# A change to a kernel

A Trainium2 kernel in raw Bass. Each change is traced through the code before it is run; then its result is given, and at the end why.

## The inputs

From the reference program:

~~~python
kernel_name = 'mk_recurrent_d1_jaxref_r4_a3bbb2'
~~~

The reference program's inputs, by name, type and shape:

~~~text
L0_attn_hidden_states: float32 [4, 1024, 512]
L0_attn_Wq: float32 [512, 2048]
L0_attn_Wk: float32 [512, 2048]
L0_attn_Wv: float32 [512, 2048]
L0_attn_Wb: float32 [512, 16]
L0_attn_bb: float32 [16]
L0_attn_Wg: float32 [512, 2048]
L0_attn_Wo: float32 [2048, 512]
L0_attn_qconv_w: float32 [2048, 4]
L0_attn_qconv_b: float32 [2048]
L0_attn_kconv_w: float32 [2048, 4]
L0_attn_kconv_b: float32 [2048]
L0_attn_qn_w: float32 [128]
L0_attn_qn_b: float32 [128]
L0_attn_kn_w: float32 [128]
L0_attn_kn_b: float32 [128]
L0_ffn_w_r: float32 [512]
L0_ffn_b_r: float32 []
L0_ffn_w1: float32 [512, 2048]
L0_ffn_b1: float32 [2048]
L0_ffn_w2: float32 [2048, 512]
L0_ffn_b2: float32 [512]
~~~

## The kernel

This version passes the check below. Parts that the changes do not touch are left out, as marked.

~~~python
from contextlib import ExitStack
import numpy as np
import concourse.bass as bass
from concourse import mybir
ALU = mybir.AluOpType
ACT = mybir.ActivationFunctionType
F32 = mybir.dt.float32
F32R = mybir.dt.float32r
I32 = mybir.dt.int32
P = 128
EPS = 1e-5
BANK = 512
class Shapes:
    def __init__(self, x, wq, wb, qn_w, w1):
        self.B, self.L, self.D = x.shape
# ... lines 16 to 19 left out
        self.KC = self.D // P
        self.NC = self.L // P
        self.HALVES = self.L // BANK
        self.SEL = self.L // 2
        self.ST = self.SEL // P
        self.N = self.B * self.H
        self.BLK = self.F // P
# ... lines 27 to 29 left out
def after(eng, sem, n):
    if isinstance(n, int) and n <= 0:
        return
    eng.wait_ge(sem, n)
# ... lines 34 to 40 left out
def row(ap, n):
    return ap[n] if isinstance(n, int) else ap[bass.ds(n, 1)].squeeze(0)
def stage_tokens(nc, s, a, scratch, keep):
    B, L, D, H, KC, NC = s.B, s.L, s.D, s.H, s.KC, s.NC
    ROUTER = 32
    with ExitStack() as ctx:
        def sb(name, shape, dt=F32):
            return ctx.enter_context(nc.sbuf_tensor("tk_" + name, shape, dt))
        def two(name, shape, dt=F32):
            return [sb(f"{name}{i}", shape, dt) for i in range(2)]
        def sem(name):
            return ctx.enter_context(nc.semaphore("tk_" + name))
# ... lines 53 to 78 left out
        S = {n: sem(n) for n in names.split()}
        x_loaded = [[sem(f"x_loaded{i}_{half}") for half in range(2)] for i in range(2)]
        w_recurrence, w_loaded = keep["w_raw"], keep["w_loaded"]
        x_rows = a["x"].rearrange("b (c p) d -> b p c d", p=P)
# ... lines 83 to 87 left out
        def _(sp):
            def load_x(par, b):
                for half in range(2):
                    chunks = slice(half * NC // 2, (half + 1) * NC // 2)
                    sp.dma_start(x_in[par][:, chunks], x_rows[b][:, chunks]).then_inc(x_loaded[par][half], 16)
            with nc.allow_non_contiguous_dma("small constants"):
                load_x(0, B - 1)
                sp.dma_start(w_raw[:, :, 0:H], a["wb"].rearrange("(k p) h -> p k h", p=P)).then_inc(S["consts_loaded"], 16)
                sp.dma_start(w_raw[:, :, ROUTER:ROUTER + 1], a["w_r"].rearrange("(k p o) -> p k o", p=P, o=1)
                             ).then_inc(S["consts_loaded"], 16)
                sp.dma_start(bias[0:H], a["bb"].rearrange("(h o) -> h o", o=1)).then_inc(S["consts_loaded"], 16)
                sp.dma_start(bias[ROUTER:ROUTER + 1], a["b_r"].rearrange("(h o) -> h o", o=1)
                             ).then_inc(S["consts_loaded"], 16)
                load_x(1, B - 2)
            for n, b, par in sequences:
# ... lines 103 to 105 left out
                elif b == 1:
                    for i in range(2):
                        for j, name in enumerate(("wq", "wk", "wv")):
                            sp.dma_start(w_recurrence[i][:, j], a[name].rearrange("(k p) n -> p k n", p=P)[:, :, i * P:(i + 1) * P]
                                         ).then_inc(w_loaded[i], 16)
# ... lines 111 to 121 left out
            for stored in ("score_stored", "decay_stored", "cum_stored"):
                sp.wait_ge(S[stored], 16 * B)
            for stored in ("hi_stored", "lo_stored"):
                sp.wait_ge(S[stored], 16 * (B - 1))
        @block.gpsimd
        def _(pool):
            nc.gpsimd.memset(minus_half[:], -0.5).then_inc(S["consts_set"], 1)
            nc.gpsimd.memset(w_hi[:].bitcast(F32), 0.0).then_inc(S["consts_set"], 1)
            nc.gpsimd.memset(w_lo[:].bitcast(F32), 0.0).then_inc(S["consts_set"], 1)
            nc.gpsimd.memset(keep["ident"][:], 0.0).then_inc(S["consts_set"], 1)
            nc.gpsimd.memset(inside[:], 1.0).then_inc(S["consts_set"], 1)
            pool.wait_ge(S["consts_set"], 5)
            nc.gpsimd.affine_select(out=keep["ident"][:], in_=keep["ident"][:], compare_op=ALU.not_equal,
                                    fill=1.0, base=0, pattern=[[-1, P]], channel_multiplier=1
                                    ).then_inc(S["consts_set"], 1)
            nc.gpsimd.memset(inside[:].rearrange("h (c t) -> h c t", t=P)[:, :, 0:1], 0.0).then_inc(S["consts_set"], 1)
# ... lines 138 to 140 left out
            pool.wait_ge(w_loaded[0], 16 * 3)
# ... lines 142 to 146 left out
        def _(act):
            act.wait_ge(S["consts_loaded"], 64)
            act.wait_ge(S["consts_set"], 3)
# ... lines 150 to 152 left out
            def normalise(n, par):
                act.wait_ge(S["shift_done"], n + 1)
                act.wait_ge(S["rstd_done"], n + 1)
                after(act, S["t_done"], KC * n)
                for c in range(NC):
                    last = nc.scalar.activation(xn[:, c], x_in[par][:, c], ACT.Identity,
                                                bias=shift[par][:, c:c + 1], scale=rstd[par][:, c:c + 1])
                last.then_inc(S["xn_done"], 1)
# ... lines 161 to 176 left out
        def _(dve):
# ... lines 178 to 207 left out
            dve.wait_ge(S["consts_set"], 7)
            for n, b, par in sequences:
# ... lines 210 to 222 left out
                nc.vector.tensor_tensor(decay[:], one_minus[:], inside[:], ALU.mult).then_inc(S["decay_done"], 1)
# ... lines 224 to 230 left out
                nc.vector.tensor_copy(keep["beta_steps"][:, :, b * H:(b + 1) * H], ps_tok[:]).then_inc(S["tok_done"], 1)
        @block.tensor
        def _(pe):
            pe.wait_ge(S["consts_set"], 6)
            for n, b, par in sequences:
# ... lines 236 to 247 left out
                for half in range(s.HALVES):
                    cols = slice(half * BANK, (half + 1) * BANK)
                    for k in range(KC):
                        nc.tensor.matmul(ps_gate[:, cols], w_hi[:, k], xt_hi[:, k, cols], start=k == 0, stop=False)
                        nc.tensor.matmul(ps_gate[:, cols], w_hi[:, k], xt_lo[:, k, cols], start=False, stop=False)
                        last = nc.tensor.matmul(ps_gate[:, cols], w_lo[:, k], xt_hi[:, k, cols],
                                                start=False, stop=k == KC - 1)
                last.then_inc(S["gate_mm"], 1)
                pe.wait_ge(S["beta_done"], n + 1)
                after(pe, S["tok_done"], n)
# ... lines 258 to 263 stand in the diff
        self.nc, self.s, self.keep = nc, s, keep
        self.x = a["x"].rearrange("b l d -> (b l) d")
        self.ids = sb("ids", [P, s.B, s.ST], I32)
        self.x_rows = sb("x_rows", [P, s.ST, s.D])
# ... lines 268 to 273 left out
        names = "ids_loaded minus_half_set x_loaded x_kept stats_done mean_done var_done rstd_done shift_done xn_done"
        self.S = {n: ctx.enter_context(nc.semaphore("kept_" + n)) for n in names.split()}
    def load_ids(self, sp, scratch):
        s = self.s
        rows = scratch["ids"].rearrange("(b h p t) o -> h p b (t o)", p=P, t=s.ST, h=s.L // s.SEL)[0]
        sp.dma_start(self.ids[:], rows).then_inc(self.S["ids_loaded"], 16)
# ... lines 280 to 291 left out
        nc, s, S = self.nc, self.s, self.S
# ... lines 293 to 312 left out
                                     ).then_inc(self.S["rstd_done"], 1)
    def shifts(self, dve, b):
        dve.wait_ge(self.S["rstd_done"], b + 1)
# ... lines 316 to 326 stand in the diff
    B, L, H, KC, NC, N = s.B, s.L, s.H, s.KC, s.NC, s.N
    TAPS = a["qconv_w"].shape[1]
    PAD = TAPS - 1
    LAG_B, LAG_C, LAG_D = 1, 2, 3
    PEELED_PAIRS = 2
    PAIRS = N // 2
    PPS = s.PAIRS_PER_SEQ
    with ExitStack() as ctx:
        def sb(name, shape, dt=F32):
            return ctx.enter_context(nc.sbuf_tensor("rc_" + name, shape, dt))
        def two(name, shape, dt=F32):
            return [sb(f"{name}{i}", shape, dt) for i in range(2)]
        def sem(name):
            return ctx.enter_context(nc.semaphore("rc_" + name))
        ident = keep["ident"]
        xt_hi, xt_lo = keep["xt_hi"], keep["xt_lo"]
# ... lines 343 to 350 stand in the diff
        k_cm = two("k_cm", [P, L])
        k_state = two("k_state", [P, NC, P])
        v_beta = two("v_beta", [P, NC, P])
        decay_all = two("decay_all", [P, L])
        cum_all = two("cum_all", [P, L])
        dmat = two("dmat", [P, NC, P])
# ... lines 357 to 359 left out
        o_sb = two("o_sb", [P, NC, P])
# ... lines 361 to 374 left out
        ps_proj = ctx.enter_context(nc.psum_tensor("rc_ps_proj", [P, 2, L], F32))
        ps_work = ctx.enter_context(nc.psum_tensor("rc_ps_work", [P, 2, L], F32))
        names = """consts_loaded consts_set v_half
            q_projected k_projected v_projected q_raw k_raw q_tap k_tap q_conv k_conv q_silu k_silu v_copied
            q_turned k_turned q_tok k_tok stats_q stats_k small_done rstd_done shift_done q_normed k_normed
# ... lines 380 to 382 left out
        S = {n: sem(n) for n in names.split()}
        S["w_split"], w_loaded = keep["w_split"], keep["w_loaded"]
        xt_loaded = [sem(f"xt_loaded{i}") for i in range(2)]
# ... lines 386 to 392 stand in the diff
        o_rows = scratch["o"].rearrange("(c p) n -> p c n", p=P)
        W_PARTS, CONV_PARTS = 3, 4
        class At:
            def __init__(self, u, par, lag=0):
# ... lines 397 to 399 left out
                self.live = not isinstance(self.i, int) or 0 <= self.i < N
        def after_step(eng, name, i, per=1, part=None):
            if isinstance(i, int):
# ... lines 403 to 405 left out
            eng.wait_ge(S[name], per * i + (per if part is None else part))
        def after_pair(eng, semaphore, pair, per=16):
            if isinstance(pair, int) and pair < 0:
                return
            eng.wait_ge(semaphore, per * pair + per)
# ... lines 411 to 423 left out
        def _(sp):
            def load_weights(pair, head):
                for par in range(2):
                    after(sp, S["w_split"], 2 * (2 * pair + par - 1))
                    for j in range(W_PARTS):
                        sp.dma_start(w_raw[par][:, j], w_views[j][:, :, bass.ds((head + par) * P, P)]
                                     ).then_inc(w_loaded[par], 16)
# ... lines 431 to 443 left out
            with nc.allow_non_contiguous_dma("per-channel constants"):
                for half in range(s.HALVES):
                    sp.sem_inc(xt_loaded[half], 32)
                for j in range(2):
                    for n, name in enumerate((("qn_w", "qn_b"), ("kn_w", "kn_b"))[j]):
                        sp.dma_start(norm[:, j, n:n + 1], a[name].rearrange("(n o) -> n o", o=1)
                                     ).then_inc(S["consts_loaded"], 16)
                sp.dma_start(score_tok[:], scratch["score"].rearrange("b (c p) -> p (b c)", p=P)
                             ).then_inc(S["consts_loaded"], 16)
                load_constants(0, 0, 0)
                with sp.Fori(0, B - 1) as b:
# ... lines 455 to 458 left out
                    for half in range(s.HALVES):
                        cols = slice(half * BANK, (half + 1) * BANK)
                        sp.wait_ge(S[("v_half", "v_projected")[half]], b * H + H)
                        for part, name in ((xt_hi, "xt_hi"), (xt_lo, "xt_lo")):
                            sp.dma_start(part[:, :, cols].bitcast(F32), row(scratch[name], b + 1)[:, :, cols]
                                         ).then_inc(xt_loaded[half], 16)
                    load_constants((b + 1) * PPS, 0, b + 1)
# ... lines 466 to 471 stand in the diff
        def _(pool):
            nc.gpsimd.memset(minus_half[:], -0.5).then_inc(S["consts_set"], 1)
            nc.gpsimd.memset(raw[0][:, 0:PAD], 0.0).then_inc(S["consts_set"], 1)
            nc.gpsimd.memset(raw[1][:, 0:PAD], 0.0).then_inc(S["consts_set"], 1)
            for c in range(NC):
                last = nc.gpsimd.tensor_copy(chunk_ident[:, c], ident[:])
            last.then_inc(S["consts_set"], 1)
            nc.gpsimd.iota(token_row[:], pattern=[[1, L]], base=0, channel_multiplier=0,
                           allow_small_or_imprecise_dtypes=True).then_inc(S["consts_set"], 1)
            nc.gpsimd.iota(token_col[:], pattern=[[0, B], [P, NC]], base=0, channel_multiplier=1,
                           allow_small_or_imprecise_dtypes=True).then_inc(S["consts_set"], 1)
            nc.gpsimd.iota(first_slot[:], pattern=[[L, B], [0, NC]], base=0, channel_multiplier=0,
                           allow_small_or_imprecise_dtypes=True).then_inc(S["consts_set"], 1)
# ... lines 485 to 492 left out
            def step(u, par):
                B_, D_, nxt = At(u, par, LAG_B), At(u, par, LAG_D), At(u, par, -1)
# ... lines 495 to 528 left out
            pool.wait_ge(S["scattered"], 16 * PAIRS)
        @block.scalar
        def _(act):
            act.wait_ge(S["consts_loaded"], 16 * 5)
            act.wait_ge(S["consts_set"], 7)
# ... lines 534 to 542 left out
            def step(u, par):
                A_, B_, C_, D_ = (At(u, par, lag) for lag in (0, LAG_B, LAG_C, LAG_D))
                proj_of = lambda pos: ps_proj[:, (par + pos) % 2]
                def ready(j, name_in, name_out, out):
# ... lines 547 to 552 left out
                    nc.scalar.activation(out[:], work(par, j), ACT.Identity,
                                         bias=norm[:, j, 1:2], scale=norm[:, j, 0:1]).then_inc(S[name_out], 1)
                def own_raw(j):
                    n = "qk"[j]
                    after_step(act, n + "_projected", A_.i)
                    after_step(act, n + "_conv", A_.i - 1, PAD)
                    nc.scalar.activation(raw[j][:, PAD:], proj_of(j), ACT.Copy).then_inc(S[n + "_raw"], 1)
                def tap(j):
                    n = "qk"[j]
# ... lines 562 to 568 stand in the diff
                    n = "qk"[j]
                    after_step(act, n + "_turned", B_.i)
                    after_step(act, n + "_back", B_.i - 1)
                    nc.scalar.activation(tok[j][:], work(par, 2 + j), ACT.Copy).then_inc(S[n + "_tok"], 1)
# ... lines 573 to 579 stand in the diff
                    silu(0)
                if A_.live:
                    own_raw(0)
                if C_.live:
                    ready(1, "k_back", "k_ready", k_cm[C_.par])
                if B_.live:
# ... lines 586 to 598 left out
                if A_.live:
                    after_step(act, "v_projected", A_.i)
                    after_step(act, "v_turned", A_.i - 2)
                    nc.scalar.activation(v_cm[par][:], proj_of(2), ACT.Copy).then_inc(S["v_copied"], 1)
                if D_.live:
# ... lines 604 to 607 left out
                    act.dma_start(o_rows[:, :, bass.ds(D_.i * P, P)], o_sb[D_.par][:]).then_inc(o_stored[D_.par], 16)
                if B_.live:
                    after_step(act, "rstd_done", B_.i)
                    after_step(act, "shift_done", B_.i)
                    for c in range(NC):
                        last = nc.scalar.activation(tok[1][:, c], tok[1][:, c], ACT.Identity,
                                                    bias=small[:, 7, 1, c:c + 1], scale=small[:, 6, 1, c:c + 1])
                    last.then_inc(S["k_normed"], 1)
# ... lines 616 to 623 stand in the diff
            dve.wait_ge(S["consts_set"], 7)
            def work(par, pos):
                return ps_work[:, (par + pos) % 2]
            def chunks(ap):
                return ap.rearrange("p (c t) -> p c t", t=P)
            def step(u, par):
                A_, B_, C_, D_ = (At(u, par, lag) for lag in (0, LAG_B, LAG_C, LAG_D))
                def convolve(j):
                    n = "qk"[j]
                    after_step(dve, n + "_raw", B_.i)
                    after_step(dve, n + "_tap", B_.i)
# ... lines 635 to 642 stand in the diff
                    after_step(dve, n + "_tok", B_.i)
                    for c in range(NC):
                        last = nc.vector.bn_stats(stats[:, j, c], tok[j][:, c])
                    last.then_inc(S["stats_" + n], 1)
                def variance():
                    m_even, q_even, m_odd, q_odd = (stats[:, :, :, n] for n in (1, 2, 4, 5))
                    after_step(dve, "stats_q", B_.i)
                    after_step(dve, "stats_k", B_.i)
                    after_step(dve, "q_normed", B_.i - 1)
                    after_step(dve, "k_normed", B_.i - 1)
# ... lines 653 to 664 left out
                def normalise():
                    after_step(dve, "rstd_done", B_.i)
                    nc.vector.scalar_tensor_tensor(out=small[:, 7], in0=small[:, 0], scalar=-0.5, in1=small[:, 6],
                                                   op0=ALU.mult, op1=ALU.mult).then_inc(S["shift_done"], 1)
                    after_step(dve, "shift_done", B_.i)
                    for c in range(NC):
                        last = nc.vector.tensor_scalar(tok[0][:, c], tok[0][:, c], small[:, 6, 0, c:c + 1],
                                                       small[:, 7, 0, c:c + 1], ALU.mult, ALU.add)
                    last.then_inc(S["q_normed"], 1)
# ... lines 674 to 676 left out
                if C_.live:
                    after_pair(dve, decay_loaded[C_.par], C_.pair)
                    after_step(dve, "scores_done", C_.i - 2)
                    nc.vector.tensor_tensor_scan(dmat[C_.par][:].rearrange("p c t -> p (c t)"), decay_all[C_.par][:],
                                                 chunk_ident[:].rearrange("p c t -> p (c t)"), 0.0,
                                                 ALU.mult, ALU.add).then_inc(S["dmat_done"], 1)
# ... lines 683 to 714 left out
                if C_.live:
# ... lines 716 to 718 left out
                    gate = keep["beta_steps"][:, :, bass.ds(C_.i, 1)].to_broadcast([P, NC, P])
# ... lines 720 to 723 left out
            def ranks(u):
# ... lines 725 to 740 left out
                nc.vector.tensor_scalar(token_id[:], token_col[:, bass.ds(u, 1)], 1.0, first_slot[:, bass.ds(u, 1)],
                                        ALU.mult, ALU.add).then_inc(S["id_done"], 1)
# ... lines 743 to 745 left out
        def _(pe):
# ... lines 747 to 752 left out
            def step(u, par):
                A_, B_, C_, D_ = (At(u, par, lag) for lag in (0, LAG_B, LAG_C, LAG_D))
                def project(pos, half):
# ... lines 756 to 763 left out
                    if pos == 0:
                        pe.wait_ge(xt_loaded[half], (A_.i // H) * 32 + 32)
                    out = ps_proj[:, (par + pos) % 2, half * BANK:(half + 1) * BANK]
                    cols = slice(half * BANK, (half + 1) * BANK)
                    for k in range(KC):
                        hi, lo = w_hi[par][:, pos, k], w_lo[par][:, pos, k]
# ... lines 770 to 788 left out
                if B_.live:
                    after_step(pe, "q_silu", B_.i)
                    after_step(pe, "q_ready", C_.i)
                    turn(work(par, 2), lambda c: act_cm[0][:, c * P:(c + 1) * P]).then_inc(S["q_turned"], 1)
                if A_.live:
                    project(1, 0)
                if B_.live:
                    after_step(pe, "k_silu", B_.i)
                    after_step(pe, "k_ready", C_.i)
                    turn(work(par, 3), lambda c: act_cm[1][:, c * P:(c + 1) * P]).then_inc(S["k_turned"], 1)
# ... lines 799 to 833 left out
                if D_.live:
# ... lines 835 to 837 left out
                    for c in range(NC):
                        out = work(par, 8)[:, c * P:(c + 1) * P]
                        last = nc.tensor.matmul(out, scores[:, c], v_beta[D_.par][:, c], start=True, stop=c == 0)
                        if c:
# ... lines 842 to 848 stand in the diff
    tag = "gt_" if gated else "ff_"
    GROUP = 4
    GROUPS = BLK // GROUP
    WIDE = GROUP * P
    with ExitStack() as ctx:
        def sb(name, shape, dt=F32):
            return ctx.enter_context(nc.sbuf_tensor(tag + name, shape, dt))
        def two(name, shape, dt=F32):
            return [sb(f"{name}{i}", shape, dt) for i in range(2)]
        def sem(name):
            return ctx.enter_context(nc.semaphore(tag + name))
        ident = keep["ident"]
        up_hi = sb("up_hi", [P, GROUPS, KC, WIDE], F32R)
# ... lines 862 to 869 stand in the diff
        wide_hi = two("wide_hi", [P, SEL], F32R)
        wide_lo = two("wide_lo", [P, SEL], F32R)
# ... lines 872 to 879 stand in the diff
            result = sb("result", [P, ST, D])
            ids_f = sb("ids_f", [P, B, ST])
            seq_shift = sb("seq_shift", [P, B, ST])
            o_ids_f = sb("o_ids_f", [P, B, ST])
        ps_up = ctx.enter_context(nc.psum_tensor(tag + "ps_up", [P, 2, SEL], F32))
        ps_turn = ctx.enter_context(nc.psum_tensor(tag + "ps_turn", [P, 2, SEL], F32))
        ps_out = ctx.enter_context(nc.psum_tensor(tag + "ps_out", [P, ST, D], F32))
        names = """consts_loaded w_hi_done w_lo_done x_turned x_hi_done x_lo_done
            up_mm wide_done wide_hi_done wide_lo_done down_mm stored"""
# ... lines 889 to 903 stand in the diff
            return isinstance(b, int) and b == B - 1
# ... lines 905 to 940 stand in the diff
                    sp.dma_start(x_rows[:], row(kept_x, b)).then_inc(S["x_loaded"], 16)
                peeled(sp, 1, B, sequence)
            if not gated:
# ... lines 944 to 950 stand in the diff
            def gather(out, source, index):
                return nc.gpsimd.indirect_dma_start(out=out, out_offset=None, in_=source,
                                                    in_offset=bass.IndirectOffsetOnAxis(ap=index, axis=0))
            def gather_o(b, g):
                if b or g > 1:
                    pool.wait_ge(S["o_turned"], BLK * b + GROUP * (g - 1))
                into = o_rows[g % 2] if gated else keep["o_rows"]
                for t in range(ST):
                    gather(into[:, t], scratch["o"].rearrange("l (g w) -> (l g) w", w=WIDE),
                           o_ids[:, g, b, t:t + 1]).then_inc(o_gathered[g % 2], 16)
            def scatter(b):
# ... lines 962 to 964 left out
                for t in range(ST):
                    nc.gpsimd.indirect_dma_start(
                        out=a["out"].rearrange("b l d -> (b l) d"),
                        out_offset=bass.IndirectOffsetOnAxis(ap=ids[:, b, t:t + 1], axis=0),
                        in_=x_rows[:, t], in_offset=None).then_inc(S["stored"], 16)
            if gated:
                for b in range(B):
                    if b:
                        gather_o(b, 0)
                    gather_o(b, 1)
                    if b:
                        scatter(b - 1)
# ... lines 977 to 979 left out
                pool.wait_ge(S["stored"], 16 * ST * B)
            else:
                nc.gpsimd.iota(seq_shift[:], pattern=[[-(L * B - 1) * GROUPS, B], [0, ST]], base=0,
                               channel_multiplier=0, allow_small_or_imprecise_dtypes=True
                               ).then_inc(S["seq_shift_set"], 1)
# ... lines 985 to 996 stand in the diff
                after(act, S["up_mm"], BLK * b)
                for k in range(KC):
                    act.wait_ge(S["x_turned"], KC * b + k + 1)
                    nc.scalar.activation(xt_hi[:, k], ps_turn[:, k % 2], ACT.Copy).then_inc(S["x_hi_done"], 1)
            def normalise(b):
                act.wait_ge(kept.S["x_loaded"], 16 * (ST * b + ST))
# ... lines 1003 to 1009 stand in the diff
                split_x(b)
                for m in range(BLK):
                    if pieces and m % GROUP == 0 and m // GROUP + 1 < GROUPS:
                        for n in range(4):
# ... lines 1014 to 1021 stand in the diff
                                             bias=b1[:, m:m + 1]).then_inc(S["wide_done"], 1)
                    act.wait_ge(S["wide_done"], BLK * b + m + 1)
                    after(act, S["down_mm"], BLK * b + m - 1)
                    nc.scalar.activation(wide_hi[m % 2][:], wide[m % 2][:], ACT.Copy).then_inc(S["wide_hi_done"], 1)
                    if not gated and m == NORM_M and not is_last(b):
                        normalise(b + 1)
                    if gated and m == SILU_M:
# ... lines 1029 to 1038 stand in the diff
            sequence(B - 1)
# ... lines 1040 to 1046 stand in the diff
                dve.wait_ge(kept.S["ids_loaded"], 16)
                nc.vector.tensor_copy(ids_f[:], ids[:]).then_inc(S["ids_f_done"], 1)
                dve.wait_ge(S["ids_f_done"], 1)
                dve.wait_ge(S["seq_shift_set"], 1)
                nc.vector.scalar_tensor_tensor(out=o_ids_f[:], in0=ids_f[:], scalar=float(B * GROUPS),
                                               in1=seq_shift[:], op0=ALU.mult, op1=ALU.add
                                               ).then_inc(S["o_ids_f_done"], 1)
                dve.wait_ge(S["o_ids_f_done"], 1)
                for g in range(GROUPS):
                    last = nc.vector.tensor_scalar(o_ids[:, g], o_ids_f[:], float(g), None, ALU.add)
                last.then_inc(S["o_ids_done"], 1)
            def finish(b):
                dve.wait_ge(S["down_mm"], BLK * b + BLK)
                if gated:
                    dve.wait_ge(S["silu_done"], b + 1)
                    for t in range(ST):
# ... lines 1063 to 1069 stand in the diff
            def plus(b):
                dve.wait_ge(S["times_done"], ST * b + ST)
                dve.wait_ge(S["x_loaded"], 16 * b + 16)
                nc.vector.tensor_tensor(x_rows[:], x_rows[:], ffn, ALU.add).then_inc(S["plus_done"], 1)
            def sequence(b, pieces=False):
                for k in range(KC):
                    dve.wait_ge(S["x_hi_done"], KC * b + k + 1)
                    nc.vector.tensor_tensor(xt_lo[:, k], ps_turn[:, k % 2], xt_hi[:, k].bitcast(F32), ALU.subtract
# ... lines 1078 to 1080 left out
                for m in range(BLK):
                    if pieces and m % GROUP == 0 and m // GROUP + 1 < GROUPS:
                        for n in range(4):
                            split_piece(4 * (m // GROUP + 1) + n)
                    if gated:
                        dve.wait_ge(S["gate_done"], BLK * b + m + 1)
# ... lines 1087 to 1093 stand in the diff
                    nc.vector.tensor_tensor(wide_lo[m % 2][:], wide[m % 2][:], wide_hi[m % 2][:].bitcast(F32),
                                            ALU.subtract).then_inc(S["wide_lo_done"], 1)
                    if gated and m == PLUS_M and not pieces:
                        plus(b - 1)
                    if not gated and not is_last(b):
                        if m == STAT_M:
# ... lines 1100 to 1115 stand in the diff
        @block.tensor
        def _(pe):
            def turn_x(b, k):
                if gated and k < 2:
                    after(pe, S["wide_done"], BLK * b + k - 1)
                else:
                    after(pe, S["x_lo_done"], KC * b + k - 1)
                for t in range(ST):
                    last = nc.tensor.transpose(ps_turn[:, k % 2, t * P:(t + 1) * P],
                                               xn_rows[:, t, k * P:(k + 1) * P], ident[:])
                last.then_inc(S["x_turned"], 1)
            def up(b, m):
                g, j = divmod(m, GROUP)
                if isinstance(b, int) and b == 0 and j % HALF_G == 0:
                    pe.wait_ge(S["w_lo_done"], 4 * g + j // HALF_G + 1)
                after(pe, S["gate_done" if gated else "wide_done"], BLK * b + m - 1)
                for k in range(KC):
# ... lines 1133 to 1135 left out
                    hi, lo = (w[:, g, k, j * P:(j + 1) * P] for w in (up_hi, up_lo))
# ... lines 1137 to 1141 left out
                if gated:
# ... lines 1143 to 1146 left out
                    else:
                        pe.wait_ge(S["wide_done"], BLK * b + m - 1)
# ... lines 1149 to 1152 left out
            def down(b, m):
                g, j = divmod(m, GROUP)
                if isinstance(b, int) and b == 0 and j % HALF_G == 0:
                    pe.wait_ge(S["w_lo_done"], 4 * g + 2 + j // HALF_G + 1)
                pe.wait_ge(S["wide_hi_done"], BLK * b + m + 1)
                pe.wait_ge(S["wide_lo_done"], BLK * b + m + 1)
                for t in range(ST):
                    if m == 0:
                        after(pe, S["times_done" if gated else "result_done"], ST * (b - 1) + t + 1)
                    cols = slice(t * P, (t + 1) * P)
                    hi, lo = wide_hi[m % 2][:, cols], wide_lo[m % 2][:, cols]
# ... lines 1164 to 1167 left out
            def sequence(b):
                if gated:
                    pe.wait_ge(keep["xn_loaded"], 16 * b + 16)
                else:
                    pe.wait_ge(kept.S["xn_done"], b + 1)
# ... lines 1173 to 1194 left out
def build(nc, a):
    s = Shapes(a["x"], a["wq"], a["wb"], a["qn_w"], a["w1"])
    def dram(name, shape, dt=F32):
        return nc.dram_tensor("scratch_" + name, shape, dt).ap()
    scratch = {
# ... lines 1200 to 1202 left out
        "decay": dram("decay", [s.N, s.L]),
        "cum": dram("cum", [s.N, s.L]),
        "o": dram("o", [s.L, s.B * s.HD]),
        "ids": dram("ids", [s.B * s.L, 1], I32),
        "kept_x": dram("kept_x", [s.B * s.SEL, s.D]),
        "kept_xn": dram("kept_xn", [s.B * s.SEL, s.D]),
        "ffn": dram("ffn", [s.B * s.SEL, s.D]),
    }
# ... lines 1211 to 1237 stand in the diff
        stage_kept_tokens(nc, s, a, scratch, keep, kept, gated=True)
def kernel(**inputs):
    import concourse.bacc as bacc
# ... lines 1241 to 1252 left out
    result = run_bass_kernel_spmd(nc, [arrays], core_ids=[0])
    return result.results[0]["out"]
~~~

## The check

Each version is built for the chip and then run in the instruction-level simulator with its race detector on. The run must end, and the outputs must be finite and agree with the reference within bounds. A version can fail by a data race, a semaphore race, a deadlock, NaN or inf, wrong values, a read of memory that it has not written, or a refusal by the build. The simulator fills memory that was never written with NaN and refuses most reads of bytes that still belong to an earlier tile.

## Change 1, to the kernel above

~~~diff
--- before.py
+++ after.py
@@ -258,6 +258,15 @@
                 for c in range(NC):
                     last = nc.tensor.transpose(ps_tok[:, c], beta[:, c * P:(c + 1) * P], keep["ident"][0:H, 0:H])
                 last.then_inc(S["tok_mm"], 1)
+def weight_piece(s, a, keep, gated, n):
+    up, down = (a["wg"], a["wo"]) if gated else (a["w1"], a["w2"])
+    g, part = divmod(n, 4)
+    first = (4 * g + 2 * (part % 2)) * P
+    place = keep["staging"][:, n % 2]
+    if part < 2:
+        return up.rearrange("(k p) n -> p k n", p=P)[:, :, first:first + 2 * P], place
+    return (down[first:first + 2 * P, :].rearrange("(m p) n -> p m n", p=P),
+            place.rearrange("p k w -> p (k w)").rearrange("p (m d) -> p m d", d=s.D))
 class KeptRows:
     def __init__(self, nc, s, a, ctx, keep):
         sb = lambda name, shape, dt=F32: ctx.enter_context(nc.sbuf_tensor("kept_" + name, shape, dt))
@@ -316,11 +325,11 @@
         self.nc.vector.scalar_tensor_tensor(out=self.shift[:], in0=self.mean_var[:, :, 0], scalar=-1.0,
                                             in1=self.rstd[:], op0=ALU.mult, op1=ALU.mult
                                             ).then_inc(self.S["shift_done"], 1)
-    def normalise(self, act, b, xn_rows):
+    def normalise(self, act, b):
         act.wait_ge(self.S["shift_done"], b + 1)
         act.wait_ge(self.S["rstd_done"], b + 1)
         for t in range(self.s.ST):
-            last = self.nc.scalar.activation(xn_rows[:, t], self.x_rows[:, t], ACT.Identity,
+            last = self.nc.scalar.activation(self.keep["xn_rows"][:, t], self.x_rows[:, t], ACT.Identity,
                                              bias=self.shift[:, t:t + 1], scale=self.rstd[:, t:t + 1])
         last.then_inc(self.S["xn_done"], 1)
 def stage_recurrence(nc, s, a, scratch, keep, kept):
@@ -343,8 +352,8 @@
         w_raw, w_hi, w_lo = keep["w_raw"], keep["w_hi"], keep["w_lo"]
         conv = two("conv", [P, 2, TAPS + 1])
         norm = sb("norm", [P, 2, 2])
-        raw = [sb("raw_q", [P, PAD + L]), sb("raw_k", [P, PAD + L])]
-        act_cm = [sb("act_q", [P, L]), sb("act_k", [P, L])]
+        raw = [keep["raw"][:, j * (PAD + L):(j + 1) * (PAD + L)] for j in range(2)]
+        act_cm = [keep["xn_rows"][:].rearrange("p t d -> p (t d)")[:, j * L:(j + 1) * L] for j in range(2)]
         tok = [sb("tok_q", [P, NC, P]), sb("tok_k", [P, NC, P])]
         v_cm = two("v_cm", [P, L])
         q_cm = two("q_cm", [P, L])
@@ -386,7 +395,7 @@
         conv_loaded = [sem(f"conv_loaded{i}") for i in range(2)]
         decay_loaded = [sem(f"decay_loaded{i}") for i in range(2)]
         cum_loaded = [sem(f"cum_loaded{i}") for i in range(2)]
-        o_stored = [sem(f"o_stored{i}") for i in range(2)]
+        o_stored = keep["o_stored"]
         w_views = [a[n].rearrange("(k p) n -> p k n", p=P) for n in ("wq", "wk", "wv")]
         conv_w = [a["qconv_w"], a["kconv_w"]]
         conv_b = [a["qconv_b"].rearrange("(n o) -> n o", o=1), a["kconv_b"].rearrange("(n o) -> n o", o=1)]
@@ -466,6 +475,11 @@
                 with sp.Fori(0, PPS - 1) as hp:
                     load_weights((B - 1) * PPS + hp + 1, hp * 2 + 2)
                     load_constants((B - 1) * PPS + hp + 1, hp * 2 + 2, B - 1)
+                sp.wait_ge(S["q_conv"], PAD * N)
+                sp.wait_ge(S["k_conv"], PAD * N)
+                for n in range(2):
+                    source, staged = weight_piece(s, a, keep, False, n)
+                    sp.dma_start(staged, source).then_inc(keep["piece_loaded"][False][n], 16)
                 sp.wait_ge(S["scattered"], 16 * PAIRS)
                 kept.load_ids(sp, scratch)
         @block.gpsimd
@@ -562,7 +576,7 @@
                     if j == 0:
                         after_pair(act, conv_loaded[par], A_.pair, 16 * CONV_PARTS)
                     after_step(act, n + "_turned", A_.i - 1)
-                    nc.scalar.activation(act_cm[j][:], proj_of(j), ACT.Identity,
+                    nc.scalar.activation(act_cm[j], proj_of(j), ACT.Identity,
                                          bias=conv[par][:, j, TAPS:TAPS + 1],
                                          scale=conv[par][:, j, PAD:TAPS]).then_inc(S[n + "_tap"], 1)
                 def tokens(j):
@@ -573,7 +587,7 @@
                 def silu(j):
                     n = "qk"[j]
                     after_step(act, n + "_conv", B_.i, PAD)
-                    nc.scalar.activation(act_cm[j][:], act_cm[j][:], ACT.Silu).then_inc(S[n + "_silu"], 1)
+                    nc.scalar.activation(act_cm[j], act_cm[j], ACT.Silu).then_inc(S[n + "_silu"], 1)
                 if C_.live:
                     ready(0, "q_back", "q_ready", q_cm[C_.par])
                 if B_.live:
@@ -616,8 +630,8 @@
             def work(par, pos):
                 return ps_work[:, (par + pos) % 2]
             steps(act, step)
-            for par in range(2):
-                act.wait_ge(o_stored[par], 16 * PAIRS)
+            act.wait_ge(S["k_turned"], N)
+            kept.normalise(act, 0)
         @block.vector
         def _(dve):
             dve.wait_ge(S["consts_loaded"], 16 * 5)
@@ -635,8 +649,8 @@
                     for t in range(PAD):
                         if t:
                             after_step(dve, n + "_conv", B_.i, PAD, t)
-                        nc.vector.scalar_tensor_tensor(out=act_cm[j][:], in0=raw[j][:, t:t + L],
-                                                       scalar=conv[B_.par][:, j, t:t + 1], in1=act_cm[j][:],
+                        nc.vector.scalar_tensor_tensor(out=act_cm[j], in0=raw[j][:, t:t + L],
+                                                       scalar=conv[B_.par][:, j, t:t + 1], in1=act_cm[j],
                                                        op0=ALU.mult, op1=ALU.add).then_inc(S[n + "_conv"], 1)
                 def statistics(j):
                     n = "qk"[j]
@@ -842,7 +856,6 @@
                             last = nc.tensor.matmul(out, q_cum[:, c * P:(c + 1) * P], states[:, c - 1],
                                                     start=False, stop=True)
                     last.then_inc(S["outputs_mm"], 1)
-            pe.wait_ge(S["consts_set"], 4)
             steps(pe, step)
 def stage_kept_tokens(nc, s, a, scratch, keep, kept, gated):
     B, L, H, KC, ST, SEL, BLK, D = s.B, s.L, s.H, s.KC, s.ST, s.SEL, s.BLK, s.D
@@ -862,8 +875,7 @@
         up_lo = sb("up_lo", [P, GROUPS, KC, WIDE], F32R)
         down_hi = sb("down_hi", [P, GROUPS, GROUP, D], F32R)
         down_lo = sb("down_lo", [P, GROUPS, GROUP, D], F32R)
-        staging = sb("staging", [P, 2, KC, WIDE // 2])
-        xn_rows, x_rows, ids = keep["xn_rows"], kept.x_rows, kept.ids
+        staging, xn_rows, x_rows, ids = keep["staging"], keep["xn_rows"], kept.x_rows, kept.ids
         xt_hi = sb("xt_hi", [P, KC, SEL], F32R)
         xt_lo = sb("xt_lo", [P, KC, SEL], F32R)
         wide = two("wide", [P, SEL])
@@ -872,8 +884,8 @@
         o_ids = keep["o_ids"]
         if gated:
             o_rows = [keep["o_rows"], sb("o_rows1", [P, ST, WIDE])]
-            gate = two("gate", [P, SEL])
-            ffn = staging[:].rearrange("p i k w -> p (i k w)").rearrange("p (t d) -> p t d", d=D)
+            gate = sb("gate", [P, SEL])
+            ffn = staging.rearrange("p i k w -> p (i k w)").rearrange("p (t d) -> p t d", d=D)
         else:
             b1 = sb("b1", [P, BLK])
             b2 = sb("b2", [P, D])
@@ -889,15 +901,13 @@
         names += """ x_loaded o_turned gate_done ffn_loaded silu_done times_done plus_done""" if gated else """
             xn_kept result_done seq_shift_set ids_f_done o_ids_f_done o_ids_done"""
         S = {n: sem(n) for n in names.split()}
-        w_loaded = [sem(f"w_loaded{i}") for i in range(2)]
+        w_loaded = keep["piece_loaded"][gated]
         o_gathered = keep["o_gathered"]
-        up_w, down_w = (a["wg"], a["wo"]) if gated else (a["w1"], a["w2"])
-        up_view = up_w.rearrange("(k p) n -> p k n", p=P)
-        down_view = down_w.rearrange("(m p) n -> p m n", p=P)
         PIECES = 4 * GROUPS
         HALF_W, HALF_G = WIDE // 2, GROUP // 2
         by_rank = lambda name: scratch[name].rearrange("(b p t) d -> b p t d", p=P, t=ST)
         ffn_rows, kept_x, kept_xn = by_rank("ffn"), by_rank("kept_x"), by_rank("kept_xn")
+        ffn_stored = keep["ffn_stored"]
         STAT_M, SHIFT_M, NORM_M = 4, 6, 9
         PLUS_M, SILU_M = 2, 13
         def is_last(b):
@@ -905,36 +915,41 @@
         def piece(n):
             g, part = divmod(n, 4)
             half = part % 2
+            staged = weight_piece(s, a, keep, gated, n)[1]
             if part < 2:
                 cols = slice(half * HALF_W, (half + 1) * HALF_W)
-                return (up_view[:, :, g * WIDE + half * HALF_W:g * WIDE + (half + 1) * HALF_W],
-                        staging[:, n % 2], up_hi[:, g, :, cols], up_lo[:, g, :, cols])
+                return staged, up_hi[:, g, :, cols], up_lo[:, g, :, cols]
             blocks = slice(half * HALF_G, (half + 1) * HALF_G)
-            staged = staging[:, n % 2].rearrange("p k w -> p (k w)").rearrange("p (m d) -> p m d", d=D)
-            return (down_view[:, g * GROUP + half * HALF_G:g * GROUP + (half + 1) * HALF_G, :],
-                    staged, down_hi[:, g, blocks], down_lo[:, g, blocks])
+            return staged, down_hi[:, g, blocks], down_lo[:, g, blocks]
         block = ctx.enter_context(nc.Block())
         @block.sync
         def _(sp):
             with nc.allow_non_contiguous_dma("per-channel constants"):
-                for n in range(PIECES):
-                    after(sp, S["w_lo_done"], n - 1)
-                    sp.dma_start(piece(n)[1], piece(n)[0]).then_inc(w_loaded[n % 2], 16)
-                    if n == 1 and not gated:
+                for n in range(2, PIECES):
+                    sp.wait_ge(S["w_lo_done"], n - 1)
+                    source, staged = weight_piece(s, a, keep, gated, n)
+                    sp.dma_start(staged, source).then_inc(w_loaded[n % 2], 16)
+                    if n == 3 and not gated:
                         sp.dma_start(b1[:], a["b1"].rearrange("(m p) -> p m", p=P)).then_inc(S["consts_loaded"], 16)
                         sp.dma_start(b2[:], a["b2"].partition_broadcast(P)).then_inc(S["consts_loaded"], 16)
                 if not gated:
+                    for n in range(2):
+                        sp.wait_ge(S["w_lo_done"], PIECES)
+                        source, staged = weight_piece(s, a, keep, True, n)
+                        sp.dma_start(staged, source).then_inc(keep["piece_loaded"][True][n], 16)
                     sp.dma_start(a["out"].rearrange("b l d -> (b l) d"),
                                  a["x"].rearrange("b l d -> (b l) d")).then_inc(keep["out_copied"], 16)
                 def sequence(b):
                     if not gated:
                         sp.wait_ge(S["result_done"], ST * b + ST)
-                        sp.dma_start(row(ffn_rows, b), result[:]).then_inc(S["stored"], 16)
+                        sp.dma_start(row(ffn_rows, b), result[:]).then_inc(ffn_stored, 16)
                         return
                     if not (isinstance(b, int) and b == 0):
                         sp.wait_ge(S["x_turned"], KC * b)
                         sp.dma_start(xn_rows[:], row(kept_xn, b)).then_inc(keep["xn_loaded"], 16)
                     sp.wait_ge(S["w_lo_done"], PIECES)
+                    if isinstance(b, int) and b == 0:
+                        sp.wait_ge(ffn_stored, 16 * B)
                     after(sp, S["plus_done"], b)
                     sp.dma_start(ffn, row(ffn_rows, b)).then_inc(S["ffn_loaded"], 16)
                     after(sp, S["stored"], 16 * ST * b)
@@ -944,7 +959,6 @@
                 sp.wait_ge(S["x_turned"], KC * B)
                 sp.wait_ge(S["xn_kept"], 16 * B)
                 sp.dma_start(xn_rows[:], kept_xn[0]).then_inc(keep["xn_loaded"], 16)
-                sp.wait_ge(S["stored"], 16 * B)
                 sp.wait_ge(kept.S["x_kept"], 16 * B)
         @block.gpsimd
         def _(pool):
@@ -985,12 +999,14 @@
                 for b in range(1, B):
                     kept.gather(pool, b)
                     kept.rstd_of(pool, b)
+                for stored in keep["o_stored"]:
+                    pool.wait_ge(stored, 16 * (s.N // 2))
                 pool.wait_ge(S["o_ids_done"], 1)
                 gather_o(0, 0)
         @block.scalar
         def _(act):
             def split_piece(n):
-                _, staged, hi, _ = piece(n)
+                staged, hi, _ = piece(n)
                 act.wait_ge(w_loaded[n % 2], 16 * (n // 2 + 1))
                 nc.scalar.activation(hi, staged, ACT.Copy).then_inc(S["w_hi_done"], 1)
             def split_x(b):
@@ -1003,7 +1019,9 @@
                 act.dma_start(row(kept_x, b), x_rows[:]).then_inc(kept.S["x_kept"], 16)
                 after(act, S["x_turned"], KC * b)
                 after(act, S["xn_kept"], 16 * b)
-                kept.normalise(act, b, xn_rows)
+                kept.normalise(act, b)
+                keep_normalised(b)
+            def keep_normalised(b):
                 act.wait_ge(kept.S["xn_done"], b + 1)
                 act.dma_start(row(kept_xn, b), xn_rows[:]).then_inc(S["xn_kept"], 16)
             def sequence(b, pieces=False):
@@ -1014,8 +1032,8 @@
                             split_piece(4 * (m // GROUP + 1) + n)
                     act.wait_ge(S["up_mm"], BLK * b + m + 1)
                     if gated:
-                        after(act, S["wide_done"], BLK * b + m - 1)
-                        nc.scalar.activation(gate[m % 2][:], ps_up[:, m % 2], ACT.Silu).then_inc(S["gate_done"], 1)
+                        after(act, S["wide_done"], BLK * b + m)
+                        nc.scalar.activation(gate[:], ps_up[:, m % 2], ACT.Silu).then_inc(S["gate_done"], 1)
                     else:
                         after(act, S["wide_lo_done"], BLK * b + m - 1)
                         nc.scalar.activation(wide[m % 2][:], ps_up[:, m % 2], ACT.Gelu_apprx_tanh,
@@ -1029,10 +1047,14 @@
                         act.wait_ge(S["ffn_loaded"], 16 * b + 16)
                         nc.scalar.activation(ffn, ffn, ACT.Silu).then_inc(S["silu_done"], 1)
             if not gated:
-                normalise(0)
-                act.wait_ge(S["consts_loaded"], 32)
+                act.dma_start(kept_x[0], x_rows[:]).then_inc(kept.S["x_kept"], 16)
+                keep_normalised(0)
             for n in range(4):
                 split_piece(n)
+            if not gated:
+                for stored in keep["o_stored"]:
+                    act.wait_ge(stored, 16 * (s.N // 2))
+                act.wait_ge(S["consts_loaded"], 32)
             sequence(0, True)
             with act.Fori(1, B - 1) as b:
                 sequence(b)
@@ -1040,7 +1062,7 @@
         @block.vector
         def _(dve):
             def split_piece(n):
-                _, staged, hi, lo = piece(n)
+                staged, hi, lo = piece(n)
                 dve.wait_ge(S["w_hi_done"], n + 1)
                 nc.vector.tensor_tensor(lo, staged, hi.bitcast(F32), ALU.subtract).then_inc(S["w_lo_done"], 1)
             def o_indices():
@@ -1063,7 +1085,7 @@
                         nc.vector.tensor_tensor(ffn[:, t], ps_out[:, t], ffn[:, t], ALU.mult
                                                 ).then_inc(S["times_done"], 1)
                 else:
-                    after(dve, S["stored"], 16 * b)
+                    after(dve, ffn_stored, 16 * b)
                     for t in range(ST):
                         nc.vector.tensor_tensor(result[:, t], ps_out[:, t], b2[:], ALU.add
                                                 ).then_inc(S["result_done"], 1)
@@ -1087,7 +1109,7 @@
                         dve.wait_ge(S["o_turned"], BLK * b + m + 1)
                         after(dve, S["wide_hi_done"], BLK * b + m - 1)
                         after(dve, S["wide_lo_done"], BLK * b + m - 1)
-                        nc.vector.tensor_tensor(wide[m % 2][:], ps_turn[:, m % 2], gate[m % 2][:], ALU.mult
+                        nc.vector.tensor_tensor(wide[m % 2][:], ps_turn[:, m % 2], gate[:], ALU.mult
                                                 ).then_inc(S["wide_done"], 1)
                     dve.wait_ge(S["wide_hi_done"], BLK * b + m + 1)
                     after(dve, S["down_mm"], BLK * b + m - 1)
@@ -1100,16 +1122,16 @@
                             kept.statistics(dve, b + 1)
                         if m == SHIFT_M:
                             kept.shifts(dve, b + 1)
+            for n in range(4):
+                split_piece(n)
             if not gated:
                 dve.wait_ge(S["consts_loaded"], 32)
-            for n in range(4):
-                split_piece(n)
             sequence(0, True)
+            if not gated:
+                o_indices()
             with dve.Fori(1, B - 1) as b:
                 sequence(b)
             sequence(B - 1)
-            if not gated:
-                o_indices()
             finish(B - 1)
             if gated:
                 plus(B - 1)
@@ -1211,27 +1233,34 @@
     with ExitStack() as ctx:
         keep = {
             "ident": ctx.enter_context(nc.sbuf_tensor("ident", [P, P], F32)),
-            "beta_steps": ctx.enter_context(nc.sbuf_tensor("beta_steps", [P, s.NC, s.N], F32)),
             "carrier_dve": ctx.enter_context(nc.semaphore("carrier_dve")),
             "carrier_pe": ctx.enter_context(nc.semaphore("carrier_pe")),
             "carrier_sp": ctx.enter_context(nc.semaphore("carrier_sp")),
             "carrier_pool": ctx.enter_context(nc.semaphore("carrier_pool")),
             "w_loaded": [ctx.enter_context(nc.semaphore(f"w_loaded{i}")) for i in range(2)],
             "w_split": ctx.enter_context(nc.semaphore("w_split")),
+            "piece_loaded": [[ctx.enter_context(nc.semaphore(f"piece_loaded{stage}_{i}")) for i in range(2)]
+                             for stage in (3, 4)],
+            "o_stored": [ctx.enter_context(nc.semaphore(f"o_stored{i}")) for i in range(2)],
+            "ffn_stored": ctx.enter_context(nc.semaphore("ffn_stored")),
             "xn_loaded": ctx.enter_context(nc.semaphore("xn_loaded")),
             "o_gathered": [ctx.enter_context(nc.semaphore(f"o_gathered{i}")) for i in range(2)],
             "out_copied": ctx.enter_context(nc.semaphore("out_copied")),
         }
         kept = KeptRows(nc, s, a, ctx, keep)
+        raw_width = s.L + a["qconv_w"].shape[1] - 1
+        keep["raw"] = ctx.enter_context(nc.sbuf_tensor("raw", [P, 2 * raw_width], F32))
+        keep["staging"] = keep["raw"][:, 0:2 * s.L].rearrange("p (i k w) -> p i k w", i=2, k=s.KC)
+        keep["xn_rows"] = ctx.enter_context(nc.sbuf_tensor("xn_rows", [P, s.ST, s.D], F32))
         with ExitStack() as first_stages:
             for part in ("xt_hi", "xt_lo"):
                 keep[part] = first_stages.enter_context(nc.sbuf_tensor(part, [P, s.KC, s.L], F32R))
+            keep["beta_steps"] = first_stages.enter_context(nc.sbuf_tensor("beta_steps", [P, s.NC, s.N], F32))
             for part, dt in (("w_raw", F32), ("w_hi", F32R), ("w_lo", F32R)):
                 keep[part] = [first_stages.enter_context(nc.sbuf_tensor(f"{part}{i}", [P, 3, s.KC, P], dt))
                               for i in range(2)]
             stage_tokens(nc, s, a, scratch, keep)
             stage_recurrence(nc, s, a, scratch, keep, kept)
-        keep["xn_rows"] = ctx.enter_context(nc.sbuf_tensor("xn_rows", [P, s.ST, s.D], F32))
         keep["o_rows"] = ctx.enter_context(nc.sbuf_tensor("o_rows", [P, s.ST, s.D], F32))
         keep["o_ids"] = ctx.enter_context(nc.sbuf_tensor("o_ids", [P, s.HD // s.D, s.B, s.ST], I32))
         stage_kept_tokens(nc, s, a, scratch, keep, kept, gated=False)
~~~

### Trace

1. The diff, hunk by hunk.
 - `weight_piece` is new: a DRAM view plus a slot of `keep["staging"]`.
 - `KeptRows.normalise` writes `keep["xn_rows"]`.
 - Recurrence: `raw` becomes slices of `keep["raw"]`, `act_cm` becomes halves of `keep["xn_rows"]`, and `o_stored` moves to `keep`.
 - Recurrence SP loads pieces 0 and 1 after `q_conv`/`k_conv`.
 - Recurrence act: the `o_stored` waits are replaced by `kept.normalise(act, 0)`.
 - Recurrence PE loses its `consts_set` wait.
 - Kept stages: `staging` is aliased, `gate` is single, `w_loaded` is `piece_loaded[gated]`, `ffn_stored` replaces `stored` for the ffn rows, SP starts at piece 2, and the first stage loads the gated pieces 0 and 1.
 - SP's last wait on the ffn store goes. Pool and act gain `o_stored` waits. DVE's constant wait and `o_indices` move.
 - `build`: new semaphores, `raw` and `xn_rows` allocated earlier, `beta_steps` scoped to the first stages.

2. Sizes. `("v_half", "v_projected")[half]` gives two halves, so L = 1024, SEL = 512, ST = 4. `ps_up`, `ps_turn` and `ps_out` must share 16 KiB, which fits D = 512, KC = 4. `xn_rows` holds 4·512 = 2048 floats = 2·L, so `act_cm` fits exactly. Staging is 2·4·256 = 2048 floats inside the 2·(1024+PAD) of `raw`. The kept stages trade an equal staging for `raw`, and lose `beta_steps` and one 2 KiB gate. Stage one grows by about 16 KiB; its total cannot be formed because its list is left out.

3. `weight_piece` indices. n = 0: columns 0:256. n = 1: 256:512. n = 2: rows 0:256, as two blocks of 128 by 512. n = 15: g = 3, first = 14·128, rows 1792:2048. The old `g * WIDE + half * HALF_W` gives the same starts. The slot view of 1024 floats reshapes to (2, 512). Closed.

4. Can the early pieces overwrite a live `raw`? Its reader is `in0=raw[j][:, t:t + L]`, which raises `q_conv` or `k_conv` once per tap, PAD per step, PAD·N in all. SP waits `PAD * N` on both. Act's writes and the pool's memsets precede those reads. Closed by `sp.wait_ge(S["k_conv"], PAD * N)`.

5. Can `kept.normalise(act, 0)` overwrite a live `act_cm`? The last readers are the PE turns; q's is issued before k's, and the Trainium skill's tensor page says matmuls complete in program order. `k_turned` ≥ N covers both. Its `shift_done` and `rstd_done` for row 0 are raised in left-out lines; the printed next-stage pool starts at `range(1, B)` and its DVE does only `b + 1`, so row 0 must be produced earlier. No printed wait there depends on act's old tail.

6. PE's removed `consts_set` wait of 4. That count covered `chunk_ident` and the `raw` pads. Their printed readers are on DVE, which waits 7. PE's printed transposes use `ident`, which stage one set. Some PE lines are left out; nothing printed fails.

7. Piece counters. Act waits `16 * (n // 2 + 1)`: piece 0 needs 16 and piece 2 needs 32 on `piece_loaded[gated][0]`. SP waits `w_lo_done` ≥ 1 before n = 2 and ≥ 14 before n = 15, so slots are free. The constants are issued after n = 3, and DVE now splits four pieces before waiting for them, so no cycle forms. The gated pieces 0 and 1 wait for all 16 `w_lo_done`, and `ffn` over staging waits for the gated `PIECES`. Closed.

8. Single `gate`. Act at m waits `wide_done` ≥ BLK·b+m, so product m−1 has consumed it. Act already waited that same value before `wide_hi` of m−1, so the wait adds no cycle. m = 0, b = 0 skips it; m = 0, b = 1 waits 16 if BLK = 16. Closed.

9. `o_sb` stores may now outlive the recurrence. Pool waits both `o_stored` before `gather_o(0, 0)`, so DRAM `o` is safe. For SBUF, `xt_hi` and `wide` are written after act's `o_stored` wait. `up_hi`, `b1`, `b2` and `seq_shift` are written without it; whether any lies over `o_sb` depends on left-out allocations. Open, not decided.

10. `result` stores may also outlive their stage. SP does `sp.dma_start(row(ffn_rows, b), result[:]).then_inc(ffn_stored, 16)`. DVE's `after(dve, ffn_stored, 16 * b)` covers the earlier b; for the last, b = B−1, value 16·B, the old cover was the removed `sp.wait_ge(S["stored"], 16 * B)`. SP's remaining waits are `x_turned`, `xn_kept` and `x_kept`, none of them about this DMA. The xn load issued after it gives no order: the DMA page says completion is not FIFO per issuing engine.

11. Does the next stage reuse those bytes? Both calls allocate the same list up to `wide_lo`; let X be the offset after it. Ungated: `b1` is BLK·4 = 64 B if BLK = 16, `b2` 2048 B, `result` 8192 B, so `result` is X+2112 to X+10304. Gated: `o_rows1` is 4·512·4 = 8192 B, X to X+8192; `gate` is X+8192 to X+10240. `result` was allocated in the stage's own `ExitStack`, so its space is free by then. Bytes X+2112 to X+8192 belong to both `result` and `o_rows1`.

12. Who writes `o_rows1` first? Gated pool, b = 0: `gather_o(0, 0)` is skipped and `gather_o(b, 1)` runs. Its guard `if b or g > 1` is false for b = 0, g = 1, so it gathers into `o_rows[1]` at once. The only wait for 16·B is on SP, before the `ffn` load, and pool does not pass through it. Does the block boundary order it? Code that carries `xn_loaded`, `o_gathered` and `piece_loaded` across boundaries and waits for them afterwards treats DMAs as outliving a block. An engine barrier orders the issue of SP's store, not its landing. So the last store's read of `result` and the gather's write of `o_rows1` are unordered. Act's first `gate` write also falls in that range, with no wait on `ffn_stored`.

13. DRAM `ffn` itself is safe: `sp.wait_ge(ffn_stored, 16 * B)` precedes the first load, and later loads follow it on SP.

14. Weighing. Aliases, counts and piece loads close. The fault present on every schedule is the missing order between the last `result` store and `gather_o(0, 1)`; a similar hazard over `o_sb` is only possible. No cycle was found. The residual doubt is whether a block's end drains DMAs. Forecast: a data race on the SBUF bytes shared by `result` and `o_rows1`.

Verdict before the run: it fails with a data race (chance of passing: 19 in 100).

### Result

The version failed with a data race.

~~~text
RaceCondition: Single-core race (core 0)
WRITE(gt_o_rows1) without proper synchronization with prior op READ(ff_result) that updates ffn_stored to 64, but this WRITE only waited on ffn_stored >= 48. Both are SDMA packets (numbered per (queue, engine) ring, over the whole run, in the order their producers registered them): prior is packets on HWDGE queue of SP (qSPDynamicHW) engines 0,1,2,3,4,5,6,7,8,9,10,11,12,13,14,15 (#552 on engine 0); current is packets on SWDGE queue 0 (qPoolDynamic) engines 0,1,2,3,4,5,6,7,8,9,10,11,12,13,14,15 (#53 on engine 0): different DMA queues, and nothing but a waited semaphore orders packets across que [cut]
Prior Instruction I-3388 :  SP DMACopy out=[dt.float32@scratch_ffn_set:R[SP_tmp_3386][[2048, 128], [1, 2048]], R64[SP_bcreg1_lo:SP_bcreg1_hi]] in=[dt.float32@ff_result_set:[[2048, 128], [1, 2048]], R64[SP_bcreg1_lo:SP_bcreg1_hi]] queue=qSPDynamicHW mode=Copy oob_is_err=True cce_op=AluOpType.bypass single_packet=False ant_dge_precooked=True  update:S[ffn_stored]+=16
Current Instruction I-5337 :  PL DMACopy out=[dt.float32@gt_o_rows1_set+512:[[2048, 128], [1, 512]]] in=[dt.float32@scratch_o_set:[[512, 16384], [1, 512]], dt.int32@o_ids_set+17:[[64, 128], [1, 1]], R[Pool_last_index_5335]] queue=qPoolDynamic mode=Copy oob_is_err=True cce_op=AluOpType.bypass single_packet=False ant_dge_precooked=False  update:S[o_gathered1]+=16
~~~

## Trying a fix

Steps 10 to 12 found it: `ff_result` is read by the store raising `ffn_stored` to 64, 16·B with B = 4, while pool's `gather_o(0, 1)` writes `gt_o_rows1` knowing only 48. Pool needs that full count; act's `gate` write, in step 12's same range, needs it too.

~~~diff
--- before.py
+++ after.py
@@ -983,4 +983,5 @@
                         in_=x_rows[:, t], in_offset=None).then_inc(S["stored"], 16)
             if gated:
+                pool.wait_ge(ffn_stored, 16 * B)
                 for b in range(B):
                     if b:
@@ -1056,4 +1057,6 @@
                     act.wait_ge(stored, 16 * (s.N // 2))
                 act.wait_ge(S["consts_loaded"], 32)
+            else:
+                act.wait_ge(ffn_stored, 16 * B)
             sequence(0, True)
             with act.Fori(1, B - 1) as b:
~~~

Pool now waits for all 64 before any gather into `o_rows1`, and act before its first `gate` write, so both overlapping tensors follow the last store's read. All B stores were issued in the previous stage and need nothing from the gated one, so no cycle forms. No space or count changes. The remaining risk is a later fault in the gated stage that this race hid; the open `o_sb` hazard of step 9 did not show before this message. Chance of passing: 86 in 100.

The patched version passed the check.

The run bears out the pool wait, which cures the reported race; the patched version was not run on a chip. "act's `gate` write, in step 12's same range, needs it too" is likely false: that write follows `up_mm`, and PE first waits for `xn_loaded`, raised by a load queued behind the store on SP's queue. No run tested that hunk alone. The act wait is then likely more order than these bytes need.

## Why change 1 failed

Before the change, SP's end-of-stage `sp.wait_ge(S["stored"], 16 * B)` protected these bytes. The deciding rule is in the message: across DMA queues only a waited semaphore orders packets. The Trainium skill's DMA page likewise names the completion semaphore as the ordering available. A chip could be harmed too: a late store could send gathered rows to `ffn`.

The trace in hindsight. The forecast was right. Steps 10 to 12 decided it: removed wait, shared bytes, unguarded gather.

Step 10, "gives no order", is too broad: within one ring a later packet's write comes after an earlier packet's read, and nothing is ordered across engines. The message shows the store on all 16 engines, and the 128-partition `xn_rows` load behind it on SP's queue also runs on all 16, so `xn_loaded` cannot reach its full count before the store's reads. Pool does not wait for that load in the printed lines, so the finding stands. Step 12's second fault, act's `gate` write, is likely ordered by `xn_loaded` through PE.

Step 2, "equal staging": `raw` is 2·PAD floats larger; only the gated stage loses a gate. Step 6's "covered" omits `minus_half`.

Steps 5, 6 and 9 rested on left-out lines. The result confirms the missing DMA order; for `o_sb` the patched version only shows that the simulator did not object.

To carry over. When an end-of-stage wait on a DMA store is removed or moved, check every engine and queue that first writes the freed source bytes in the next stage, not only the queue that reads the stored data.
